# A change to a kernel

A Trainium2 kernel in raw Bass for eight cores. Each change is traced through the code before it is run; then its result is given, and at the end why.

## The inputs

From the reference program:

~~~python
kernel_name = 'mk_seq_preln_d1_jaxref_2048_43f538'
~~~

The reference program's inputs, by name, type and shape, before any split over the cores:

~~~text
L0_attn_x: float32 [4, 2048, 2048]
L0_attn_w_dq: float32 [2048, 768]
L0_attn_g_q: float32 [768]
L0_attn_w_uq: float32 [768, 3072]
L0_attn_w_dkv: float32 [2048, 512]
L0_attn_w_kr: float32 [2048, 64]
L0_attn_g_kv: float32 [512]
L0_attn_w_uk: float32 [512, 2048]
L0_attn_w_uv: float32 [512, 2048]
L0_attn_w_o: float32 [2048, 2048]
L0_ffn_wq_gate: int32 [5632, 2048]
L0_ffn_s_gate: float32 [5632]
L0_ffn_wq_up: int32 [5632, 2048]
L0_ffn_s_up: float32 [5632]
L0_ffn_wq_down: int32 [2048, 5632]
L0_ffn_s_down: float32 [2048]
~~~

## The kernel

This version passes the check below. Parts that the changes do not touch are left out, as marked.

~~~python
import math
import numpy as np
import ml_dtypes
import concourse.bass as bass
import concourse.mybir as mybir
from concourse.bass_utils import run_bass_kernel_spmd
F32 = mybir.dt.float32
BF16 = mybir.dt.bfloat16
I32 = mybir.dt.int32
AF = mybir.ActivationFunctionType
ALU = mybir.AluOpType
AX = mybir.AxisListType
S = 2048
DM = 2048
H = 16
NOPE = 128
RD = 64
VD = 128
QL = 768
KVL = 512
HID = 5632
NQ = 1024
HG = 4
NGRP = 4
SLOT_K = (8, 16)
SCALE = float(1.0 / math.sqrt(192.0))
LN_EPS = 1e-5
RMS_EPS = 1e-6
MAGIC = 8388608.0
WP = S + NQ
C_HI = 6.28125
C_MID = float(np.float32(2 * np.pi - C_HI))
C_LO = float(np.float64(2 * np.pi) - np.float64(C_HI) - np.float64(np.float32(C_MID)))
INV2PI = float(1.0 / (2 * np.pi))
LOG1E4_32 = float(np.log(10000.0) / 32.0)
class Count:
    def __init__(self, nc, name, table):
        self.guard = nc.semaphore(name)
        self.h = self.guard.__enter__()
        self.name, self.table, self.n = name, table, 0
    def up(self, *key, by=1):
        self.n += by
        self.table[(self.name,) + key] = self.n
        return self.h, by
    def dma(self, *key):
        return self.up(*key, by=16)
    def at(self, *key):
        return self.h, self.table.get((self.name,) + key, 1)
    def now(self):
        return self.h, self.n
class Alloc:
    def __init__(self, nc):
        self.nc = nc
        self.guards = {}
        self.order = {}
        self.k = 0
    def put(self, name, g):
        t = g.__enter__()
        self.guards[name] = g
        self.order[name] = self.k
        self.k += 1
        return t
    def sb(self, name, shape, dt, side=None):
        return self.put(name, self.nc.sbuf_tensor("%s__%d" % (name, self.k), shape, dt, side=side))
    def ps(self, name, shape):
        return self.put(name, self.nc.psum_tensor("%s__%d" % (name, self.k), shape, F32))
    def free(self, *names):
        for name in sorted(names, key=lambda n: -self.order[n]):
            self.guards.pop(name).__exit__(None, None, None)
            self.order.pop(name)
class Mem:
    pass
def dram(nc):
    d = Mem()
    def inp(name, shape, dt=F32):
        return nc.dram_tensor(name, shape, dt, kind="ExternalInput").ap()
    d.x_full = inp("x_full", [S, DM])
    d.x_q = inp("x_q", [NQ, DM])
# ... lines 79 to 88 left out
    d.w_o = inp("w_o", [H * VD, DM])
    d.wq_gate = inp("wq_gate", [HID, DM], I32)
    d.s_gate_t = inp("s_gate_t", [128, 44])
    d.wq_up = inp("wq_up", [HID, DM], I32)
    d.s_up_t = inp("s_up_t", [128, 44])
    d.wq_down = inp("wq_down", [DM, HID], I32)
    d.s_down_r = inp("s_down_r", [1, DM])
    d.y_out = nc.dram_tensor("y", [NQ, DM], F32, kind="ExternalOutput").ap()
    d.g_scr = nc.dram_tensor("g_scr", [HID, DM], BF16, kind="Internal").ap()
    d.u_scr = nc.dram_tensor("u_scr", [HID, DM], BF16, kind="Internal").ap()
    d.d_scr = nc.dram_tensor("d_scr", [DM, HID], BF16, kind="Internal").ap()
    d.x1_scr = nc.dram_tensor("x1_scr", [NQ, DM], F32, kind="Internal").ap()
    return d
def memory(nc):
    al, m = Alloc(nc), Mem()
    m.al = al
    sb, ps = al.sb, al.ps
    m.ones_col = sb("ones_col", [128, 1], BF16)
    m.ones_cf = sb("ones_cf", [128, 1], F32)
    m.epsln = sb("epsln", [128, 1], F32)
    m.epsrms = sb("epsrms", [128, 1], F32)
    m.ones_mat = sb("ones_mat", [128, 128], BF16)
    m.ones_rf = sb("ones_rf", [1, 128], F32)
    m.ones_rb = sb("ones_rb", [1, 512], BF16)
    m.sgate_c = sb("sgate_c", [128, 44], F32)
    m.sup_c = sb("sup_c", [128, 44], F32)
    m.gq_c = sb("gq_c", [128, 6], F32)
    m.gkv_c = sb("gkv_c", [128, 4], F32)
    m.gmeta_sb = sb("gmeta_sb", [1, 2], F32)
    m.gcol = sb("gcol", [128, 2], F32)
# ... lines 119 to 182 left out
    m.ctx = sb("ctx", [128, 16, NQ], BF16, side="right")
# ... lines 184 to 204 left out
    m.wo_sb = sb("wo_sb", [128, 16, DM], BF16, side="right")
    m.h2T = sb("h2T", [128, 16, NQ], BF16)
    m.xqst = sb("xqst", [128, 2, DM], F32, side="right")
    m.x1st = sb("x1st", [128, 2, DM], F32, side="right")
    m.h2st = sb("h2st", [128, 2, DM], BF16, side="right")
    m.sqstf = sb("sqstf", [128, DM], F32, side="right")
    m.st1f = sb("st1f", [128, 8], F32, side="right")
    m.ps_f = [ps("ps_f%d" % i, [128, 512]) for i in range(4)]
    al.free("ps_f3", "ps_f2", "ps_f1", "ps_f0")
    al.free("st1f", "sqstf", "h2st", "x1st", "xqst")
    al.free("wo_sb")
    al.free("ctx")
    m.sdbc = sb("sdbc", [128, DM], F32)
    m.nact = sb("nact", [1, NQ], BF16)
    m.x1r = sb("x1r", [128, 2, 512], F32)
    m.y1 = sb("y1", [128, 2, 512], F32)
    m.sdrow = sb("sdrow", [1, DM], F32)
    m.act_sb = sb("act_sb", [128, 44, NQ], BF16, side="right")
    m.slab = [sb("slab0", [128, 16, 512], BF16, side="right"),
              sb("slab1", [128, 16, 512], BF16, side="right")]
    m.gate_sb = sb("gate_sb", [128, 8, 512], BF16, side="right")
    m.dslab = [sb("dslab0", [128, 4, 512], BF16, side="right"),
               sb("dslab1", [128, 4, 512], BF16, side="right")]
    m.ps_g = [ps("ps_g0", [128, 512]), ps("ps_g1", [128, 512])]
    m.ps_u = [ps("ps_u0", [128, 512]), ps("ps_u1", [128, 512])]
    m.ps_as = ps("ps_as", [1, 1024])
    m.ps_sd = ps("ps_sd", [128, 512])
    al.free("ps_sd", "ps_as", "ps_u1", "ps_u0", "ps_g1", "ps_g0")
    m.ps_d = [ps("ps_d%d" % i, [128, 512]) for i in range(8)]
    return m
class Signals:
    def __init__(self, nc, table):
        def c(name):
            return Count(nc, name, table)
        self.pe, self.dve, self.act, self.pool = c("pe_done"), c("dve_done"), c("act_done"), c("pool_done")
        self.small = c("small_in")
        self.x_in = [c("x_in0"), c("x_in1")]
        self.turned = [c("turned0"), c("turned1")]
        self.weight_in = c("weight_in")
        self.weight0_in = c("weight0_in")
        self.cast_out = c("cast_out")
        self.moved = c("moved")
        self.x1_out = [c("x1_out0"), c("x1_out1")]
        self.slab_in = [c("slab_in0"), c("slab_in1")]
        self.dslab_in = [c("dslab_in0"), c("dslab_in1")]
        self.x1_in = [c("x1_in0"), c("x1_in1")]
        self.y_out = [c("y_out0"), c("y_out1")]
    def leave(self):
        every = [self.pe, self.dve, self.act, self.pool, self.small, *self.x_in, *self.turned, self.weight_in,
                 self.weight0_in, self.cast_out, self.moved, *self.x1_out, *self.slab_in, *self.dslab_in,
                 *self.x1_in, *self.y_out]
        for c in reversed(every):
            c.guard.__exit__(None, None, None)
def is_masked(sl, kc):
    return sl == 0 or kc >= 8
def sync_program(e, d, m, s):
# ... lines 261 to 266 left out
        src = d.x_full[w * 512:(w + 1) * 512, :] if w < 4 else d.x_q[(w - 4) * 512:(w - 3) * 512, :]
# ... lines 268 to 287 left out
    e.wait_ge(*s.pe.at("attention", NGRP - 1))
    e.wait_ge(*s.dve.at("ctx", NGRP - 1))
    e.wait_ge(*s.act.at("exp all", NGRP - 1))
    for tt in range(8):
        b = tt % 2
        if tt >= 2:
            e.wait_ge(*s.dve.at("x1", tt - 2, 3))
        e.dma_start(out=m.xqst[:, b:b + 1, :], in_=d.x_q[tt * 128:(tt + 1) * 128, :]).then_inc(*s.x_in[b].dma("ln2", tt))
        e.wait_ge(*s.dve.at("x1", tt, 3))
        e.dma_start(out=d.x1_scr[tt * 128:(tt + 1) * 128, :], in_=m.x1st[:, b:b + 1, :]).then_inc(*s.x1_out[b].dma(tt))
        e.wait_ge(*s.act.at("ln2 h", tt))
        e.dma_start(out=m.h2T[:, :, tt * 128:(tt + 1) * 128], in_=m.h2st[:, b:b + 1, :],
                    transpose=True).then_inc(*s.turned[b].dma("ln2", tt))
    e.dma_start(out=m.sdrow[:, :], in_=d.s_down_r).then_inc(*s.small.dma("s_down"))
    e.wait_ge(*s.dve.at("s_down"))
    for b in range(2):
        e.wait_ge(*s.x1_out[b].at(6 + b))
        e.wait_ge(*s.turned[b].at("ln2", 6 + b))
    e.wait_ge(*s.cast_out.at(NGRP - 1))
    for sec in range(11):
        for which in range(2):
            src = d.g_scr if which == 0 else d.u_scr
            if sec:
                e.wait_ge(*s.pe.at("gate up", sec - 1, which))
            e.dma_start(out=m.slab[which][:, :, :], in_=src[sec * 512:(sec + 1) * 512, :],
                        transpose=True).then_inc(*s.slab_in[which].dma(sec))
    for ds in range(4):
        for sec in range(11):
            i = ds * 11 + sec
            b = sec % 2
            if ds or sec >= 2:
                p = (ds, sec - 2) if sec >= 2 else (ds - 1, 10 if b == 0 else 9)
                e.wait_ge(*s.pe.at("down", *p))
            e.dma_start(out=m.dslab[b][:, :, :], in_=d.d_scr[ds * 512:(ds + 1) * 512, sec * 512:(sec + 1) * 512],
                        transpose=True).then_inc(*s.dslab_in[b].dma(i))
        for tt in range(8):
            b = tt % 2
            if ds or tt >= 2:
                p = (ds, tt - 2) if tt >= 2 else (ds - 1, 6 + b)
                e.wait_ge(*s.dve.at("y", *p))
            e.dma_start(out=m.x1r[:, b:b + 1, :],
                        in_=d.x1_scr[tt * 128:(tt + 1) * 128, ds * 512:(ds + 1) * 512]).then_inc(*s.x1_in[b].dma(ds, tt))
            e.wait_ge(*s.dve.at("y", ds, tt))
            e.dma_start(out=d.y_out[tt * 128:(tt + 1) * 128, ds * 512:(ds + 1) * 512],
                        in_=m.y1[:, b:b + 1, :]).then_inc(*s.y_out[b].dma(ds, tt))
    for b in range(2):
        e.wait_ge(*s.y_out[b].at(3, 6 + b))
def gpsimd_program(e, d, m, s):
    e.iota(m.iota_pq[:, :], [[-1, 512]], base=0, channel_multiplier=1,
           allow_small_or_imprecise_dtypes=True).then_inc(*s.pool.up("iota rows"))
    e.iota(m.invfr[:, :], [[0, 1]], base=0, channel_multiplier=1,
# ... lines 339 to 350 left out
    for g in range(NGRP):
# ... lines 352 to 361 left out
        e.wait_ge(*s.pe.at("norms", g))
        pieces = []
        for j in range(4):
            pieces.append((d.g_scr[j * 1408:(j + 1) * 1408, :], d.wq_gate[j * 1408:(j + 1) * 1408, :]))
            pieces.append((d.u_scr[j * 1408:(j + 1) * 1408, :], d.wq_up[j * 1408:(j + 1) * 1408, :]))
            pieces.append((d.d_scr[j * 512:(j + 1) * 512, :], d.wq_down[j * 512:(j + 1) * 512, :]))
        for dst, src in pieces[3 * g:3 * g + 3]:
            e.dma_start(out=dst, in_=src).then_inc(*s.cast_out.dma(g))
    e.wait_ge(*s.pe.at("attention", NGRP - 1))
    e.wait_ge(*s.dve.at("ctx", NGRP - 1))
    e.wait_ge(*s.act.at("exp all", NGRP - 1))
    e.dma_start(out=m.wo_sb[:, 0:8, :], in_=d.w_o[0:1024, :].rearrange("(c p) f -> p c f", p=128)).then_inc(*s.weight_in.dma("o 0"))
    e.dma_start(out=m.wo_sb[:, 8:16, :], in_=d.w_o[1024:2048, :].rearrange("(c p) f -> p c f", p=128)).then_inc(*s.weight_in.dma("o 1"))
def tensor_program(t, d, m, s):
# ... lines 376 to 385 left out
        ps = m.ps_c if w < 4 else m.ps_c2
# ... lines 387 to 511 left out
    t.wait_ge(*s.dve.at("ctx", NGRP - 1))
    t.wait_ge(*s.weight_in.at("o 1"))
    for tt in range(8):
        for ds in range(4):
            if tt:
                t.wait_ge(*s.dve.at("x1", tt - 1, ds))
            for c in range(16):
                i = t.matmul(m.ps_f[ds][:, :], m.ctx[:, c:c + 1, tt * 128:(tt + 1) * 128],
                             m.wo_sb[:, c:c + 1, ds * 512:(ds + 1) * 512], start=(c == 0), stop=(c == 15))
            i.then_inc(*pe.up("o", tt, ds))
    t.wait_ge(*s.small.at("s_down"))
    t.wait_ge(*s.dve.at("ln2 shift", 7))
    for j in range(4):
        if j:
            t.wait_ge(*s.dve.at("s_down piece", j - 1))
        t.matmul(m.ps_sd[:, :], m.ones_rf[0:1, 0:128], m.sdrow[0:1, j * 512:(j + 1) * 512],
                 start=True, stop=True).then_inc(*pe.up("s_down", j))
    for b in range(2):
        t.wait_ge(*s.turned[b].at("ln2", 6 + b))
    for sec in range(11):
        for which in range(2):
            t.wait_ge(*s.slab_in[which].at(sec))
            for hcl in range(4):
                hc = sec * 4 + hcl
                for nt in range(2):
                    pp = (m.ps_g if which == 0 else m.ps_u)[nt]
                    if hc:
                        t.wait_ge(*(s.act.at("silu", hc - 1, nt) if which == 0 else s.dve.at("act", hc - 1, nt)))
                    for c in range(16):
                        i = t.matmul(pp[:, :], m.slab[which][:, c:c + 1, hcl * 128:(hcl + 1) * 128],
                                     m.h2T[:, c:c + 1, nt * 512:(nt + 1) * 512], start=(c == 0), stop=(c == 15))
                    last = hcl == 3 and nt == 1
                    i.then_inc(*(pe.up("gate up", sec, which) if last else pe.up("gate" if which == 0 else "up", hc, nt)))
                    if which == 1:
                        t.wait_ge(*s.dve.at("act", hc, nt))
                        i = t.matmul(m.ps_as[0:1, nt * 512:(nt + 1) * 512], m.ones_col[:, 0:1],
                                     m.act_sb[:, hc:hc + 1, nt * 512:(nt + 1) * 512], start=(hc == 0), stop=(hc == 43))
                        if hc == 43:
                            i.then_inc(*pe.up("act sums", nt))
    t.wait_ge(*s.act.at("act sums"))
    for ds in range(4):
        for sec in range(11):
            t.wait_ge(*s.dslab_in[sec % 2].at(ds * 11 + sec))
            for j in range(4):
                hc = sec * 4 + j
                for tt in range(8):
                    if hc == 0 and ds:
                        t.wait_ge(*s.dve.at("y", ds - 1, tt))
                    i = t.matmul(m.ps_d[tt][:, :], m.act_sb[:, hc:hc + 1, tt * 128:(tt + 1) * 128],
                                 m.dslab[sec % 2][:, j:j + 1, :], start=(hc == 0), stop=False)
            i.then_inc(*pe.up("down", ds, sec))
        for tt in range(8):
            t.matmul(m.ps_d[tt][:, :], m.nact[0:1, tt * 128:(tt + 1) * 128], m.ones_rb[0:1, :],
                     start=False, stop=True).then_inc(*pe.up("down sum", ds, tt))
def score_index(g, sl, hl, kc):
    return (g * HG * sum(SLOT_K)) + sl * HG * SLOT_K[0] + hl * SLOT_K[sl] + kc
def vector_program(v, d, m, s):
    dve = s.dve
    def after():
        if dve.n:
            v.wait_ge(*dve.now())
    for tile, value in ((m.ones_col, 1.0), (m.ones_cf, 1.0), (m.epsln, LN_EPS), (m.epsrms, RMS_EPS), (m.kmaxn, 0.0),
                        (m.ones_mat, 1.0), (m.ones_rb, 1.0), (m.ones_rf, 1.0)):
# ... lines 575 to 577 left out
    for i in range(2):
# ... lines 579 to 593 left out
    for part in (C_HI, C_MID, C_LO):
        after()
        v.tensor_scalar(m.rt_t1[:, :], m.rt_k[:, :], part, None, ALU.mult).then_inc(*dve.up("part"))
# ... lines 597 to 772 left out
    for tt in range(8):
        b = tt % 2
        for ds in range(4):
            v.wait_ge(*s.pe.at("o", tt, ds))
            v.wait_ge(*s.x_in[b].at("ln2", tt))
            if tt >= 2:
                v.wait_ge(*s.x1_out[b].at(tt - 2))
                v.wait_ge(*s.act.at("ln2 h", tt - 2))
            after()
            v.tensor_add(m.x1st[:, b:b + 1, ds * 512:(ds + 1) * 512], m.ps_f[ds][:, :],
                         m.xqst[:, b:b + 1, ds * 512:(ds + 1) * 512]).then_inc(*dve.up("x1", tt, ds))
        if tt:
            v.wait_ge(*s.act.at("ln2 h", tt - 1))
        ln_stats(m.st1f, m.x1st[:, b:b + 1, :], "ln2", tt)
    for j in range(4):
        v.wait_ge(*s.pe.at("s_down", j))
        after()
        v.tensor_copy(m.sdbc[:, j * 512:(j + 1) * 512],
                      m.ps_sd[:, :]).then_inc(*(dve.up("s_down") if j == 3 else dve.up("s_down piece", j)))
    for b in range(2):
        v.wait_ge(*s.turned[b].at("ln2", 6 + b))
        v.wait_ge(*s.x1_out[b].at(6 + b))
    for hc in range(44):
        for nt in range(2):
            sec, last = hc // 4, hc % 4 == 3 and nt == 1
            v.wait_ge(*(s.pe.at("gate up", sec, 1) if last else s.pe.at("up", hc, nt)))
            v.wait_ge(*s.act.at("silu", hc, nt))
            gi = (hc % 4) * 2 + nt
            after()
            v.scalar_tensor_tensor(m.act_sb[:, hc:hc + 1, nt * 512:(nt + 1) * 512], m.ps_u[nt][:, :], m.sup_c[:, hc:hc + 1],
                                   m.gate_sb[:, gi:gi + 1, :], ALU.mult, ALU.mult).then_inc(*dve.up("act", hc, nt))
    for ds in range(4):
        for tt in range(8):
            b = tt % 2
            v.wait_ge(*s.pe.at("down sum", ds, tt))
            v.wait_ge(*s.x1_in[b].at(ds, tt))
            if ds or tt >= 2:
                p = (ds, tt - 2) if tt >= 2 else (ds - 1, 6 + b)
                v.wait_ge(*s.y_out[b].at(*p))
            after()
            v.tensor_mul(m.y1[:, b:b + 1, :], m.ps_d[tt][:, :], m.sdbc[:, ds * 512:(ds + 1) * 512]).then_inc(*dve.up("scaled", ds, tt))
            after()
            v.tensor_add(m.y1[:, b:b + 1, :], m.y1[:, b:b + 1, :], m.x1r[:, b:b + 1, :]).then_inc(*dve.up("y", ds, tt))
def scalar_program(a, d, m, s):
    act = s.act
    def after():
        if act.n:
            a.wait_ge(*act.now())
# ... lines 821 to 828 left out
    def ln(st, sq, xa, ha, key, i):
        after()
        a.activation(sq, xa, AF.Square, accum_out=st[:, 1:2]).then_inc(*act.up(key + " squares", i))
        a.wait_ge(*s.dve.at(key + " var", i))
        after()
        a.activation(st[:, 5:6], st[:, 3:4], AF.Sqrt, bias=m.epsln[:, 0:1]).then_inc(*act.up(key + " dev", i))
        a.wait_ge(*s.dve.at(key + " shift", i))
        after()
        if i >= 2:
            a.wait_ge(*s.turned[i % 2].at(key, i - 2))
        a.activation(ha, xa, AF.Identity, bias=st[:, 7:8], scale=st[:, 6:7]).then_inc(*act.up(key + " h", i))
# ... lines 840 to 846 left out
        ps = m.ps_c if w < 4 else m.ps_c2
# ... lines 848 to 898 left out
    for tt in range(8):
        b = tt % 2
        a.wait_ge(*s.dve.at("ln2 sum", tt))
        ln(m.st1f, m.sqstf[:, :], m.x1st[:, b:b + 1, :], m.h2st[:, b:b + 1, :], "ln2", tt)
    for b in range(2):
        a.wait_ge(*s.turned[b].at("ln2", 6 + b))
        a.wait_ge(*s.x1_out[b].at(6 + b))
    for sec in range(11):
        for hcl in range(4):
            hc = sec * 4 + hcl
            for nt in range(2):
                a.wait_ge(*(s.pe.at("gate up", sec, 0) if hcl == 3 and nt == 1 else s.pe.at("gate", hc, nt)))
                if sec:
                    a.wait_ge(*s.dve.at("act", hc - 4, nt))
                gi = hcl * 2 + nt
                after()
                a.activation(m.gate_sb[:, gi:gi + 1, :], (m.ps_g[nt])[:, :], AF.Silu,
                             scale=m.sgate_c[:, hc:hc + 1]).then_inc(*act.up("silu", hc, nt))
    for nt in range(2):
        a.wait_ge(*s.pe.at("act sums", nt))
    after()
    a.activation(m.nact[0:1, :], m.ps_as[0:1, :], AF.Copy, scale=-128.0).then_inc(*act.up("act sums"))
def lay_out(table):
    nc = bass.Bass("TRN2", target_bir_lowering=False)
    d, m, s = dram(nc), memory(nc), Signals(nc, table)
    with nc.Block() as block:
        block.sync(lambda e: sync_program(e, d, m, s))
        block.tensor(lambda e: tensor_program(e, d, m, s))
        block.vector(lambda e: vector_program(e, d, m, s))
        block.scalar(lambda e: scalar_program(e, d, m, s))
        block.gpsimd(lambda e: gpsimd_program(e, d, m, s))
    s.leave()
    return nc
def build_nc():
    table = {}
    lay_out(table)
    return lay_out(table)
_cache = {}
def kernel(**inputs):
    f = lambda k: np.ascontiguousarray(np.asarray(inputs[k], dtype=np.float32))
    x = f("L0_attn_x")
    w = {
# ... lines 941 to 951 left out
        "s_down_r": np.ascontiguousarray(f("L0_ffn_s_down").reshape(1, DM)),
        "wq_gate": np.ascontiguousarray(np.asarray(inputs["L0_ffn_wq_gate"], dtype=np.int32)),
        "wq_up": np.ascontiguousarray(np.asarray(inputs["L0_ffn_wq_up"], dtype=np.int32)),
        "wq_down": np.ascontiguousarray(np.asarray(inputs["L0_ffn_wq_down"], dtype=np.int32)),
# ... lines 956 to 983 left out
~~~

## The check

Each version is built for the chip and then run in the instruction-level simulator with its race detector on. The run must end, and the outputs must be finite and agree with the reference within bounds. A version can fail by a data race, a semaphore race, a deadlock, NaN or inf, wrong values, a read of memory that it has not written, or a refusal by the build. The simulator fills memory that was never written with NaN and refuses most reads of bytes that still belong to an earlier tile.

## Change 1, to the kernel above

~~~diff
--- before.py
+++ after.py
@@ -28,6 +28,11 @@
 RMS_EPS = 1e-6
 MAGIC = 8388608.0
 WP = S + NQ
+NH = HID // 128
+TOP = 229344
+STG = 3
+RING = 6
+AHEAD = 4
 C_HI = 6.28125
 C_MID = float(np.float32(2 * np.pi - C_HI))
 C_LO = float(np.float64(2 * np.pi) - np.float64(C_HI) - np.float64(np.float32(C_MID)))
@@ -44,6 +49,8 @@
         return self.h, by
     def dma(self, *key):
         return self.up(*key, by=16)
+    def also(self, *key):
+        self.table[(self.name,) + key] = self.n
     def at(self, *key):
         return self.h, self.table.get((self.name,) + key, 1)
     def now(self):
@@ -87,16 +94,13 @@
     d.w_uk = inp("w_uk", [KVL, H * NOPE])
     d.w_uv = inp("w_uv", [KVL, H * VD])
     d.w_o = inp("w_o", [H * VD, DM])
-    d.wq_gate = inp("wq_gate", [HID, DM], I32)
-    d.s_gate_t = inp("s_gate_t", [128, 44])
-    d.wq_up = inp("wq_up", [HID, DM], I32)
-    d.s_up_t = inp("s_up_t", [128, 44])
-    d.wq_down = inp("wq_down", [DM, HID], I32)
-    d.s_down_r = inp("s_down_r", [1, DM])
+    d.wg = inp("wg", [NH, 128, DM], I32)
+    d.s_gate_t = inp("s_gate_t", [128, NH])
+    d.wu = inp("wu", [NH, 128, DM], I32)
+    d.s_up_t = inp("s_up_t", [128, NH])
+    d.wd = inp("wd", [4, 11, 128, 2048], I32)
+    d.s_down_b = inp("s_down_b", [128, DM])
     d.y_out = nc.dram_tensor("y", [NQ, DM], F32, kind="ExternalOutput").ap()
-    d.g_scr = nc.dram_tensor("g_scr", [HID, DM], BF16, kind="Internal").ap()
-    d.u_scr = nc.dram_tensor("u_scr", [HID, DM], BF16, kind="Internal").ap()
-    d.d_scr = nc.dram_tensor("d_scr", [DM, HID], BF16, kind="Internal").ap()
     d.x1_scr = nc.dram_tensor("x1_scr", [NQ, DM], F32, kind="Internal").ap()
     return d
 def memory(nc):
@@ -109,12 +113,14 @@
     m.epsrms = sb("epsrms", [128, 1], F32)
     m.ones_mat = sb("ones_mat", [128, 128], BF16)
     m.ones_rf = sb("ones_rf", [1, 128], F32)
-    m.ones_rb = sb("ones_rb", [1, 512], BF16)
     m.sgate_c = sb("sgate_c", [128, 44], F32)
     m.sup_c = sb("sup_c", [128, 44], F32)
     m.gq_c = sb("gq_c", [128, 6], F32)
     m.gkv_c = sb("gkv_c", [128, 4], F32)
+    m.iden = sb("iden", [128, 128], BF16)
+    m.idif = sb("idif", [128, 128], F32)
     m.gmeta_sb = sb("gmeta_sb", [1, 2], F32)
+    m.st2 = [sb("st2%d" % i, [128, 32], F32) for i in range(2)]
     m.gcol = sb("gcol", [128, 2], F32)
     m.iota_pq = sb("iota_pq", [128, 512], F32)
     m.kmaxn = sb("kmaxn", [1, 16], F32)
@@ -202,36 +208,32 @@
             "sqs", "vtok", "kno", "qpe_ext", "q_no")
     al.free("wuv0_sb", "wuk0_sb", "wuq0_sb")
     al.free("kpe_sq", "kpe_ext", "kvT", "cq_sb", "masks")
-    m.wo_sb = sb("wo_sb", [128, 16, DM], BF16, side="right")
-    m.h2T = sb("h2T", [128, 16, NQ], BF16)
-    m.xqst = sb("xqst", [128, 2, DM], F32, side="right")
-    m.x1st = sb("x1st", [128, 2, DM], F32, side="right")
-    m.h2st = sb("h2st", [128, 2, DM], BF16, side="right")
-    m.sqstf = sb("sqstf", [128, DM], F32, side="right")
-    m.st1f = sb("st1f", [128, 8], F32, side="right")
-    m.ps_f = [ps("ps_f%d" % i, [128, 512]) for i in range(4)]
-    al.free("ps_f3", "ps_f2", "ps_f1", "ps_f0")
-    al.free("st1f", "sqstf", "h2st", "x1st", "xqst")
-    al.free("wo_sb")
-    al.free("ctx")
-    m.sdbc = sb("sdbc", [128, DM], F32)
-    m.nact = sb("nact", [1, NQ], BF16)
-    m.x1r = sb("x1r", [128, 2, 512], F32)
-    m.y1 = sb("y1", [128, 2, 512], F32)
-    m.sdrow = sb("sdrow", [1, DM], F32)
-    m.act_sb = sb("act_sb", [128, 44, NQ], BF16, side="right")
-    m.slab = [sb("slab0", [128, 16, 512], BF16, side="right"),
-              sb("slab1", [128, 16, 512], BF16, side="right")]
-    m.gate_sb = sb("gate_sb", [128, 8, 512], BF16, side="right")
-    m.dslab = [sb("dslab0", [128, 4, 512], BF16, side="right"),
-               sb("dslab1", [128, 4, 512], BF16, side="right")]
-    m.ps_g = [ps("ps_g0", [128, 512]), ps("ps_g1", [128, 512])]
-    m.ps_u = [ps("ps_u0", [128, 512]), ps("ps_u1", [128, 512])]
-    m.ps_as = ps("ps_as", [1, 1024])
-    m.ps_sd = ps("ps_sd", [128, 512])
-    al.free("ps_sd", "ps_as", "ps_u1", "ps_u0", "ps_g1", "ps_g0")
-    m.ps_d = [ps("ps_d%d" % i, [128, 512]) for i in range(8)]
+    second_memory(nc, m)
     return m
+def second_memory(nc, m):
+    def at(name, shape, dt, top_kb):
+        return nc.alloc_sbuf_tensor_at(name, shape, dt, offset=TOP - top_kb * 1024)
+    m.wo_sb = at("wo_sb", [128, 16, DM], BF16, 96)
+    m.act_sb = at("act_sb", [128, NH, NQ], BF16, 96)
+    m.sdbc = at("sdbc", [128, DM], F32, 8)
+    m.h2T = at("h2T", [128, 16, NQ], BF16, 128)
+    m.stg = [at("stg%d" % i, [128, 2048], I32, 152 - 8 * i) for i in range(STG)]
+    m.ring = [at("ring%d" % i, [128, 2048], BF16, 176 - 4 * i) for i in range(RING)]
+    m.x1t = [at("x1t%d" % i, [128, DM], F32, 192 - 8 * i) for i in range(2)]
+    m.x1r = [at("x1r%d" % i, [128, 512], F32, 192 - 2 * i) for i in range(4)]
+    m.y1 = [at("y1%d" % i, [128, 512], F32, 184 - 2 * i) for i in range(4)]
+    m.h2 = [at("h2%d" % i, [128, DM], BF16, 200 - 4 * i) for i in range(2)]
+    m.gate = [at("gate%d" % i, [128, NQ], BF16, 204 - 2 * i) for i in range(2)]
+    al = m.al
+    m.ps_o = [al.ps("ps_o%d" % i, [128, 512]) for i in range(6)]
+    m.ps_t = al.put("ps_t", nc.psum_tensor("ps_t__h2", [128, 16, 128], BF16))
+    al.free("ps_t", *["ps_o%d" % i for i in range(6)])
+    m.ps_gate, m.ps_up = [], []
+    for i in range(2):
+        m.ps_gate.append(al.ps("ps_gate%d" % i, [128, 1024]))
+        m.ps_up.append(al.ps("ps_up%d" % i, [128, 1024]))
+    al.free("ps_gate0", "ps_gate1", "ps_up0", "ps_up1")
+    m.ps_y = [al.ps("ps_y%d" % i, [128, 512]) for i in range(8)]
 class Signals:
     def __init__(self, nc, table):
         def c(name):
@@ -242,17 +244,16 @@
         self.turned = [c("turned0"), c("turned1")]
         self.weight_in = c("weight_in")
         self.weight0_in = c("weight0_in")
-        self.cast_out = c("cast_out")
+        self.wo_in = [c("wo_in%d" % i) for i in range(4)]
         self.moved = c("moved")
         self.x1_out = [c("x1_out0"), c("x1_out1")]
-        self.slab_in = [c("slab_in0"), c("slab_in1")]
-        self.dslab_in = [c("dslab_in0"), c("dslab_in1")]
-        self.x1_in = [c("x1_in0"), c("x1_in1")]
-        self.y_out = [c("y_out0"), c("y_out1")]
+        self.stg_in = [c("stg_in%d" % i) for i in range(STG)]
+        self.s_down_in = c("s_down_in")
+        self.x1_in = [c("x1_in%d" % i) for i in range(4)]
+        self.y_out = [c("y_out%d" % i) for i in range(4)]
     def leave(self):
         every = [self.pe, self.dve, self.act, self.pool, self.small, *self.x_in, *self.turned, self.weight_in,
-                 self.weight0_in, self.cast_out, self.moved, *self.x1_out, *self.slab_in, *self.dslab_in,
-                 *self.x1_in, *self.y_out]
+                 self.weight0_in, *self.wo_in, self.moved, *self.x1_out, *self.stg_in, self.s_down_in, *self.x1_in, *self.y_out]
         for c in reversed(every):
             c.guard.__exit__(None, None, None)
 def is_masked(sl, kc):
@@ -285,56 +286,12 @@
         for hl in range(HG):
             e.wait_ge(*s.dve.at("bound", g, hl))
             e.dma_start(out=m.qpe_ext[64:65, hl * NQ:(hl + 1) * NQ], in_=m.bnd_row[0:1, :]).then_inc(*s.moved.dma("bound", g, hl))
-    e.wait_ge(*s.pe.at("attention", NGRP - 1))
-    e.wait_ge(*s.dve.at("ctx", NGRP - 1))
-    e.wait_ge(*s.act.at("exp all", NGRP - 1))
-    for tt in range(8):
-        b = tt % 2
-        if tt >= 2:
-            e.wait_ge(*s.dve.at("x1", tt - 2, 3))
-        e.dma_start(out=m.xqst[:, b:b + 1, :], in_=d.x_q[tt * 128:(tt + 1) * 128, :]).then_inc(*s.x_in[b].dma("ln2", tt))
-        e.wait_ge(*s.dve.at("x1", tt, 3))
-        e.dma_start(out=d.x1_scr[tt * 128:(tt + 1) * 128, :], in_=m.x1st[:, b:b + 1, :]).then_inc(*s.x1_out[b].dma(tt))
-        e.wait_ge(*s.act.at("ln2 h", tt))
-        e.dma_start(out=m.h2T[:, :, tt * 128:(tt + 1) * 128], in_=m.h2st[:, b:b + 1, :],
-                    transpose=True).then_inc(*s.turned[b].dma("ln2", tt))
-    e.dma_start(out=m.sdrow[:, :], in_=d.s_down_r).then_inc(*s.small.dma("s_down"))
-    e.wait_ge(*s.dve.at("s_down"))
-    for b in range(2):
-        e.wait_ge(*s.x1_out[b].at(6 + b))
-        e.wait_ge(*s.turned[b].at("ln2", 6 + b))
-    e.wait_ge(*s.cast_out.at(NGRP - 1))
-    for sec in range(11):
-        for which in range(2):
-            src = d.g_scr if which == 0 else d.u_scr
-            if sec:
-                e.wait_ge(*s.pe.at("gate up", sec - 1, which))
-            e.dma_start(out=m.slab[which][:, :, :], in_=src[sec * 512:(sec + 1) * 512, :],
-                        transpose=True).then_inc(*s.slab_in[which].dma(sec))
-    for ds in range(4):
-        for sec in range(11):
-            i = ds * 11 + sec
-            b = sec % 2
-            if ds or sec >= 2:
-                p = (ds, sec - 2) if sec >= 2 else (ds - 1, 10 if b == 0 else 9)
-                e.wait_ge(*s.pe.at("down", *p))
-            e.dma_start(out=m.dslab[b][:, :, :], in_=d.d_scr[ds * 512:(ds + 1) * 512, sec * 512:(sec + 1) * 512],
-                        transpose=True).then_inc(*s.dslab_in[b].dma(i))
-        for tt in range(8):
-            b = tt % 2
-            if ds or tt >= 2:
-                p = (ds, tt - 2) if tt >= 2 else (ds - 1, 6 + b)
-                e.wait_ge(*s.dve.at("y", *p))
-            e.dma_start(out=m.x1r[:, b:b + 1, :],
-                        in_=d.x1_scr[tt * 128:(tt + 1) * 128, ds * 512:(ds + 1) * 512]).then_inc(*s.x1_in[b].dma(ds, tt))
-            e.wait_ge(*s.dve.at("y", ds, tt))
-            e.dma_start(out=d.y_out[tt * 128:(tt + 1) * 128, ds * 512:(ds + 1) * 512],
-                        in_=m.y1[:, b:b + 1, :]).then_inc(*s.y_out[b].dma(ds, tt))
-    for b in range(2):
-        e.wait_ge(*s.y_out[b].at(3, 6 + b))
+    sync_second(e, d, m, s)
 def gpsimd_program(e, d, m, s):
     e.iota(m.iota_pq[:, :], [[-1, 512]], base=0, channel_multiplier=1,
            allow_small_or_imprecise_dtypes=True).then_inc(*s.pool.up("iota rows"))
+    e.iota(m.idif[:, :], [[-1, 128]], base=0, channel_multiplier=1,
+           allow_small_or_imprecise_dtypes=True).then_inc(*s.pool.up("iota identity"))
     e.iota(m.invfr[:, :], [[0, 1]], base=0, channel_multiplier=1,
            allow_small_or_imprecise_dtypes=True).then_inc(*s.pool.up("iota freq"))
     e.iota(m.rt_ang[:, 0:S], [[1, S]], base=0, channel_multiplier=0,
@@ -359,19 +316,7 @@
                     .rearrange("(c p) f -> p c f", p=128)).then_inc(*count.dma("uk", g))
         e.dma_start(out=wuv[:, :, :], in_=d.w_uv[:, g * HG * VD:(g + 1) * HG * VD]
                     .rearrange("(c p) f -> p c f", p=128)).then_inc(*count.dma("uv", g))
-        e.wait_ge(*s.pe.at("norms", g))
-        pieces = []
-        for j in range(4):
-            pieces.append((d.g_scr[j * 1408:(j + 1) * 1408, :], d.wq_gate[j * 1408:(j + 1) * 1408, :]))
-            pieces.append((d.u_scr[j * 1408:(j + 1) * 1408, :], d.wq_up[j * 1408:(j + 1) * 1408, :]))
-            pieces.append((d.d_scr[j * 512:(j + 1) * 512, :], d.wq_down[j * 512:(j + 1) * 512, :]))
-        for dst, src in pieces[3 * g:3 * g + 3]:
-            e.dma_start(out=dst, in_=src).then_inc(*s.cast_out.dma(g))
-    e.wait_ge(*s.pe.at("attention", NGRP - 1))
-    e.wait_ge(*s.dve.at("ctx", NGRP - 1))
-    e.wait_ge(*s.act.at("exp all", NGRP - 1))
-    e.dma_start(out=m.wo_sb[:, 0:8, :], in_=d.w_o[0:1024, :].rearrange("(c p) f -> p c f", p=128)).then_inc(*s.weight_in.dma("o 0"))
-    e.dma_start(out=m.wo_sb[:, 8:16, :], in_=d.w_o[1024:2048, :].rearrange("(c p) f -> p c f", p=128)).then_inc(*s.weight_in.dma("o 1"))
+    gpsimd_second(e, d, m, s)
 def tensor_program(t, d, m, s):
     pe = s.pe
     t.wait_ge(*s.small.at("constants"))
@@ -509,60 +454,7 @@
                                      start=(k1 == 0), stop=(k1 == nk - 1))
                         last = sl == 1 and hl == HG - 1 and k1 == nk - 1
                         i.then_inc(*(pe.up("attention", g) if last else pe.up("values", i1)))
-    t.wait_ge(*s.dve.at("ctx", NGRP - 1))
-    t.wait_ge(*s.weight_in.at("o 1"))
-    for tt in range(8):
-        for ds in range(4):
-            if tt:
-                t.wait_ge(*s.dve.at("x1", tt - 1, ds))
-            for c in range(16):
-                i = t.matmul(m.ps_f[ds][:, :], m.ctx[:, c:c + 1, tt * 128:(tt + 1) * 128],
-                             m.wo_sb[:, c:c + 1, ds * 512:(ds + 1) * 512], start=(c == 0), stop=(c == 15))
-            i.then_inc(*pe.up("o", tt, ds))
-    t.wait_ge(*s.small.at("s_down"))
-    t.wait_ge(*s.dve.at("ln2 shift", 7))
-    for j in range(4):
-        if j:
-            t.wait_ge(*s.dve.at("s_down piece", j - 1))
-        t.matmul(m.ps_sd[:, :], m.ones_rf[0:1, 0:128], m.sdrow[0:1, j * 512:(j + 1) * 512],
-                 start=True, stop=True).then_inc(*pe.up("s_down", j))
-    for b in range(2):
-        t.wait_ge(*s.turned[b].at("ln2", 6 + b))
-    for sec in range(11):
-        for which in range(2):
-            t.wait_ge(*s.slab_in[which].at(sec))
-            for hcl in range(4):
-                hc = sec * 4 + hcl
-                for nt in range(2):
-                    pp = (m.ps_g if which == 0 else m.ps_u)[nt]
-                    if hc:
-                        t.wait_ge(*(s.act.at("silu", hc - 1, nt) if which == 0 else s.dve.at("act", hc - 1, nt)))
-                    for c in range(16):
-                        i = t.matmul(pp[:, :], m.slab[which][:, c:c + 1, hcl * 128:(hcl + 1) * 128],
-                                     m.h2T[:, c:c + 1, nt * 512:(nt + 1) * 512], start=(c == 0), stop=(c == 15))
-                    last = hcl == 3 and nt == 1
-                    i.then_inc(*(pe.up("gate up", sec, which) if last else pe.up("gate" if which == 0 else "up", hc, nt)))
-                    if which == 1:
-                        t.wait_ge(*s.dve.at("act", hc, nt))
-                        i = t.matmul(m.ps_as[0:1, nt * 512:(nt + 1) * 512], m.ones_col[:, 0:1],
-                                     m.act_sb[:, hc:hc + 1, nt * 512:(nt + 1) * 512], start=(hc == 0), stop=(hc == 43))
-                        if hc == 43:
-                            i.then_inc(*pe.up("act sums", nt))
-    t.wait_ge(*s.act.at("act sums"))
-    for ds in range(4):
-        for sec in range(11):
-            t.wait_ge(*s.dslab_in[sec % 2].at(ds * 11 + sec))
-            for j in range(4):
-                hc = sec * 4 + j
-                for tt in range(8):
-                    if hc == 0 and ds:
-                        t.wait_ge(*s.dve.at("y", ds - 1, tt))
-                    i = t.matmul(m.ps_d[tt][:, :], m.act_sb[:, hc:hc + 1, tt * 128:(tt + 1) * 128],
-                                 m.dslab[sec % 2][:, j:j + 1, :], start=(hc == 0), stop=False)
-            i.then_inc(*pe.up("down", ds, sec))
-        for tt in range(8):
-            t.matmul(m.ps_d[tt][:, :], m.nact[0:1, tt * 128:(tt + 1) * 128], m.ones_rb[0:1, :],
-                     start=False, stop=True).then_inc(*pe.up("down sum", ds, tt))
+    tensor_second(t, d, m, s)
 def score_index(g, sl, hl, kc):
     return (g * HG * sum(SLOT_K)) + sl * HG * SLOT_K[0] + hl * SLOT_K[sl] + kc
 def vector_program(v, d, m, s):
@@ -571,10 +463,12 @@
         if dve.n:
             v.wait_ge(*dve.now())
     for tile, value in ((m.ones_col, 1.0), (m.ones_cf, 1.0), (m.epsln, LN_EPS), (m.epsrms, RMS_EPS), (m.kmaxn, 0.0),
-                        (m.ones_mat, 1.0), (m.ones_rb, 1.0), (m.ones_rf, 1.0)):
+                        (m.ones_mat, 1.0), (m.ones_rf, 1.0)):
         after()
         v.memset(tile[:, :], value).then_inc(*dve.up("ones"))
     v.wait_ge(*s.pool.at("iota"))
+    after()
+    v.tensor_scalar(m.iden[:, :], m.idif[:, :], 0.0, None, ALU.is_equal).then_inc(*dve.up("identity"))
     for i in range(2):
         v.wait_ge(*s.pe.at("positions", i))
         after()
@@ -770,49 +664,7 @@
                 gh = g * HG + hl
                 v.scalar_tensor_tensor(m.ctx[:, gh:gh + 1, qs:qs + 512], m.ps_cx[hl % 2][:, :], 1.0, m.rec_sb[:, :],
                                        ALU.mult, ALU.mult).then_inc(*(dve.up("ctx", g) if last else dve.up("ctx", g, sl, hl)))
-    for tt in range(8):
-        b = tt % 2
-        for ds in range(4):
-            v.wait_ge(*s.pe.at("o", tt, ds))
-            v.wait_ge(*s.x_in[b].at("ln2", tt))
-            if tt >= 2:
-                v.wait_ge(*s.x1_out[b].at(tt - 2))
-                v.wait_ge(*s.act.at("ln2 h", tt - 2))
-            after()
-            v.tensor_add(m.x1st[:, b:b + 1, ds * 512:(ds + 1) * 512], m.ps_f[ds][:, :],
-                         m.xqst[:, b:b + 1, ds * 512:(ds + 1) * 512]).then_inc(*dve.up("x1", tt, ds))
-        if tt:
-            v.wait_ge(*s.act.at("ln2 h", tt - 1))
-        ln_stats(m.st1f, m.x1st[:, b:b + 1, :], "ln2", tt)
-    for j in range(4):
-        v.wait_ge(*s.pe.at("s_down", j))
-        after()
-        v.tensor_copy(m.sdbc[:, j * 512:(j + 1) * 512],
-                      m.ps_sd[:, :]).then_inc(*(dve.up("s_down") if j == 3 else dve.up("s_down piece", j)))
-    for b in range(2):
-        v.wait_ge(*s.turned[b].at("ln2", 6 + b))
-        v.wait_ge(*s.x1_out[b].at(6 + b))
-    for hc in range(44):
-        for nt in range(2):
-            sec, last = hc // 4, hc % 4 == 3 and nt == 1
-            v.wait_ge(*(s.pe.at("gate up", sec, 1) if last else s.pe.at("up", hc, nt)))
-            v.wait_ge(*s.act.at("silu", hc, nt))
-            gi = (hc % 4) * 2 + nt
-            after()
-            v.scalar_tensor_tensor(m.act_sb[:, hc:hc + 1, nt * 512:(nt + 1) * 512], m.ps_u[nt][:, :], m.sup_c[:, hc:hc + 1],
-                                   m.gate_sb[:, gi:gi + 1, :], ALU.mult, ALU.mult).then_inc(*dve.up("act", hc, nt))
-    for ds in range(4):
-        for tt in range(8):
-            b = tt % 2
-            v.wait_ge(*s.pe.at("down sum", ds, tt))
-            v.wait_ge(*s.x1_in[b].at(ds, tt))
-            if ds or tt >= 2:
-                p = (ds, tt - 2) if tt >= 2 else (ds - 1, 6 + b)
-                v.wait_ge(*s.y_out[b].at(*p))
-            after()
-            v.tensor_mul(m.y1[:, b:b + 1, :], m.ps_d[tt][:, :], m.sdbc[:, ds * 512:(ds + 1) * 512]).then_inc(*dve.up("scaled", ds, tt))
-            after()
-            v.tensor_add(m.y1[:, b:b + 1, :], m.y1[:, b:b + 1, :], m.x1r[:, b:b + 1, :]).then_inc(*dve.up("y", ds, tt))
+    vector_second(v, d, m, s)
 def scalar_program(a, d, m, s):
     act = s.act
     def after():
@@ -896,28 +748,231 @@
                     a.activation(m.p_sb[:, kc % 3:kc % 3 + 1, :], m.ps_sT[kc % 2][:, :], AF.Exp,
                                  scale=SCALE).then_inc(*act.up("exp", it))
         act.table[("act_done", "exp all", g)] = act.n
+    scalar_second(a, d, m, s)
+def ring_free(s, i):
+    return s.pe.at("used", i - RING)
+def sync_second(e, d, m, s):
+    e.wait_ge(*s.pe.at("attention", NGRP - 1))
+    e.wait_ge(*s.dve.at("ctx", NGRP - 1))
+    e.wait_ge(*s.act.at("exp all", NGRP - 1))
+    def weights(i):
+        if i >= STG:
+            e.wait_ge(*s.dve.at("cast", i - STG))
+        if i < 2 * NH:
+            src = (d.wg if i % 2 == 0 else d.wu)[i // 2, :, :]
+        else:
+            src = d.wd[(i - 2 * NH) // 11, (i - 2 * NH) % 11, :, :]
+        e.dma_start(out=m.stg[i % STG][:, :], in_=src).then_inc(*s.stg_in[i % STG].dma(i))
     for tt in range(8):
         b = tt % 2
-        a.wait_ge(*s.dve.at("ln2 sum", tt))
-        ln(m.st1f, m.sqstf[:, :], m.x1st[:, b:b + 1, :], m.h2st[:, b:b + 1, :], "ln2", tt)
-    for b in range(2):
-        a.wait_ge(*s.turned[b].at("ln2", 6 + b))
-        a.wait_ge(*s.x1_out[b].at(6 + b))
-    for sec in range(11):
-        for hcl in range(4):
-            hc = sec * 4 + hcl
-            for nt in range(2):
-                a.wait_ge(*(s.pe.at("gate up", sec, 0) if hcl == 3 and nt == 1 else s.pe.at("gate", hc, nt)))
-                if sec:
-                    a.wait_ge(*s.dve.at("act", hc - 4, nt))
-                gi = hcl * 2 + nt
-                after()
-                a.activation(m.gate_sb[:, gi:gi + 1, :], (m.ps_g[nt])[:, :], AF.Silu,
-                             scale=m.sgate_c[:, hc:hc + 1]).then_inc(*act.up("silu", hc, nt))
-    for nt in range(2):
-        a.wait_ge(*s.pe.at("act sums", nt))
-    after()
-    a.activation(m.nact[0:1, :], m.ps_as[0:1, :], AF.Copy, scale=-128.0).then_inc(*act.up("act sums"))
+        if tt >= 2:
+            e.wait_ge(*s.act.at("ln2 h", tt - 2))
+            e.wait_ge(*s.x1_out[b].at(tt - 2))
+        e.dma_start(out=m.x1t[b][:, :], in_=d.x_q[tt * 128:(tt + 1) * 128, :]).then_inc(*s.x_in[b].dma("ln2", tt))
+        if tt < AHEAD:
+            weights(tt)
+    for i in range(AHEAD, 2 * NH + 44):
+        weights(i)
+def gpsimd_second(e, d, m, s):
+    e.wait_ge(*s.pe.at("attention", NGRP - 1))
+    e.wait_ge(*s.dve.at("ctx", NGRP - 1))
+    e.wait_ge(*s.act.at("exp all", NGRP - 1))
+    for ds in range(4):
+        e.dma_start(out=m.wo_sb[:, :, ds * 512:(ds + 1) * 512],
+                    in_=d.w_o[:, ds * 512:(ds + 1) * 512].rearrange("(c p) f -> p c f", p=128)).then_inc(*s.wo_in[ds].dma("o"))
+    for tt in range(8):
+        e.wait_ge(*s.dve.at("x1", tt, 3))
+        e.dma_start(out=d.x1_scr[tt * 128:(tt + 1) * 128, :], in_=m.x1t[tt % 2][:, :]).then_inc(*s.x1_out[tt % 2].dma(tt))
+    e.wait_ge(*s.pe.at("o", 7, 3))
+    e.dma_start(out=m.sdbc[:, :], in_=d.s_down_b).then_inc(*s.s_down_in.dma("s_down"))
+    e.wait_ge(*s.x1_out[0].at(6))
+    e.wait_ge(*s.x1_out[1].at(7))
+    e.wait_ge(*s.act.at("ln2 h", 7))
+    for ds in range(4):
+        for tt in range(8):
+            i = ds * 8 + tt
+            b = i % 4
+            if i >= 4:
+                e.wait_ge(*s.dve.at("y", i - 4))
+                e.dma_start(out=d.y_out[((i - 4) % 8) * 128:((i - 4) % 8 + 1) * 128, (i - 4) // 8 * 512:((i - 4) // 8 + 1) * 512],
+                            in_=m.y1[b][:, :]).then_inc(*s.y_out[b].dma(i - 4))
+            e.dma_start(out=m.x1r[b][:, :],
+                        in_=d.x1_scr[tt * 128:(tt + 1) * 128, ds * 512:(ds + 1) * 512]).then_inc(*s.x1_in[b].dma(i))
+    for i in range(28, 32):
+        b = i % 4
+        e.wait_ge(*s.dve.at("y", i))
+        e.dma_start(out=d.y_out[(i % 8) * 128:(i % 8 + 1) * 128, 1536:2048], in_=m.y1[b][:, :]).then_inc(*s.y_out[b].dma(i))
+    for i in range(28, 32):
+        e.wait_ge(*s.y_out[i % 4].at(i))
+def o_bank(tt, ds):
+    return (tt * 4 + ds + 4) % 6
+def tensor_second(t, d, m, s):
+    pe = s.pe
+    def turn(tt):
+        t.wait_ge(*s.act.at("ln2 h", tt))
+        if tt:
+            t.wait_ge(*s.dve.at("h2T", tt - 1))
+            t.wait_ge(*s.act.at("h2T", tt - 1))
+        for c in range(16):
+            i = t.transpose(m.ps_t[:, c, :], m.h2[tt % 2][:, c * 128:(c + 1) * 128], m.iden[:, :])
+            if c in (7, 15):
+                i.then_inc(*pe.up("h2 turned", tt, c // 8))
+    t.wait_ge(*s.dve.at("ctx", NGRP - 1))
+    for tt in range(8):
+        for ds in range(4):
+            if tt == 0:
+                t.wait_ge(*s.wo_in[ds].at("o"))
+            n = tt * 4 + ds
+            if n >= 6:
+                t.wait_ge(*s.dve.at("x1", (n - 6) // 4, (n - 6) % 4))
+            for c in range(16):
+                i = t.matmul(m.ps_o[o_bank(tt, ds)][:, :], m.ctx[:, c:c + 1, tt * 128:(tt + 1) * 128],
+                             m.wo_sb[:, c:c + 1, ds * 512:(ds + 1) * 512], start=(c == 0), stop=(c == 15))
+            i.then_inc(*pe.up("o", tt, ds))
+        if tt:
+            turn(tt - 1)
+    def gate_up(hc, which, nt):
+        g = 2 * hc + which
+        pp = (m.ps_up if which else m.ps_gate)[hc % 2]
+        for c in range(16):
+            i = t.matmul(pp[:, nt * 512:(nt + 1) * 512], m.ring[g % RING][:, c * 128:(c + 1) * 128],
+                         m.h2T[:, c:c + 1, nt * 512:(nt + 1) * 512], start=(c == 0), stop=(c == 15))
+        return i
+    t.wait_ge(*s.dve.at("h2T", 3))
+    t.wait_ge(*s.act.at("h2T", 3))
+    t.wait_ge(*s.dve.at("x1", 7, 3))
+    for which in range(2):
+        t.wait_ge(*s.dve.at("cast", which))
+        gate_up(0, which, 0)
+    turn(7)
+    t.wait_ge(*s.dve.at("h2T", 7))
+    t.wait_ge(*s.act.at("h2T", 7))
+    for hc in range(NH):
+        for which in range(2):
+            g = 2 * hc + which
+            if hc:
+                t.wait_ge(*s.dve.at("cast", g))
+            if hc >= 2:
+                t.wait_ge(*(s.dve.at("act", hc - 2) if which else s.act.at("silu", hc - 2)))
+            for nt in range(1 if hc == 0 else 0, 2):
+                i = gate_up(hc, which, nt)
+            i.then_inc(*pe.up("gate up", hc, which))
+            pe.also("used", g)
+    for ds in range(4):
+        g0 = 2 * NH + ds * 11
+        def part(s0, s1, tt):
+            for sec in range(s0, s1):
+                for j in range(4):
+                    hc = sec * 4 + j
+                    i = t.matmul(m.ps_y[tt][:, :], m.act_sb[:, hc:hc + 1, tt * 128:(tt + 1) * 128],
+                                 m.ring[(g0 + sec) % RING][:, j * 512:(j + 1) * 512], start=(hc == 0), stop=(hc == NH - 1))
+            return i
+        t.wait_ge(*s.dve.at("cast", g0))
+        t.wait_ge(*s.dve.at("cast", g0 + 1))
+        for tt in range(8):
+            if ds:
+                t.wait_ge(*s.dve.at("y", (ds - 1) * 8 + tt))
+            elif tt == 0:
+                t.wait_ge(*s.dve.at("act", NH - 2))
+            elif tt == 4:
+                t.wait_ge(*s.dve.at("act", NH - 1))
+            i = part(0, 2, tt)
+        i.then_inc(*pe.up("used", g0))
+        pe.also("used", g0 + 1)
+        for sec in range(2, 9):
+            t.wait_ge(*s.dve.at("cast", g0 + sec))
+            for j in range(4):
+                hc = sec * 4 + j
+                for tt in range(8):
+                    i = t.matmul(m.ps_y[tt][:, :], m.act_sb[:, hc:hc + 1, tt * 128:(tt + 1) * 128],
+                                 m.ring[(g0 + sec) % RING][:, j * 512:(j + 1) * 512], start=False, stop=False)
+            i.then_inc(*pe.up("used", g0 + sec))
+        t.wait_ge(*s.dve.at("cast", g0 + 9))
+        t.wait_ge(*s.dve.at("cast", g0 + 10))
+        for tt in range(8):
+            part(9, 11, tt).then_inc(*pe.up("y", ds * 8 + tt))
+        pe.also("used", g0 + 9)
+        pe.also("used", g0 + 10)
+def vector_second(v, d, m, s):
+    dve = s.dve
+    def cast(i):
+        v.wait_ge(*s.stg_in[i % STG].at(i))
+        if i >= RING:
+            v.wait_ge(*ring_free(s, i))
+        v.tensor_scalar(m.ring[i % RING][:, :], m.stg[i % STG][:, :], -128.0, None, ALU.add).then_inc(*dve.up("cast", i))
+    v.wait_ge(*s.act.at("exp all", NGRP - 1))
+    for tt in range(8):
+        b = tt % 2
+        st = m.st2[b]
+        for ds in range(4):
+            v.wait_ge(*s.pe.at("o", tt, ds))
+            if ds == 0:
+                v.wait_ge(*s.x_in[b].at("ln2", tt))
+            xp = m.x1t[b][:, ds * 512:(ds + 1) * 512]
+            v.tensor_add(xp, m.ps_o[o_bank(tt, ds)][:, :], xp).then_inc(*dve.up("x1", tt, ds))
+            v.wait_ge(*dve.now())
+            v.bn_stats(st[:, ds * 6:(ds + 1) * 6], xp).then_inc(*dve.up("x1 stats", tt, ds))
+        v.wait_ge(*dve.now())
+        v.bn_aggr(st[:, 24:26], st[:, 0:24]).then_inc(*dve.up("ln2 var", tt))
+        if tt:
+            h2t_left(v, m, s, tt - 1)
+        if tt < AHEAD:
+            cast(tt)
+        v.wait_ge(*s.act.at("ln2 dev", tt))
+        v.reciprocal(st[:, 27:28], st[:, 26:27]).then_inc(*dve.up("ln2 rdev", tt))
+        v.wait_ge(*dve.now())
+        v.tensor_scalar(st[:, 28:29], st[:, 24:25], st[:, 27:28], -1.0, ALU.mult, ALU.mult).then_inc(*dve.up("ln2 shift", tt))
+    h2t_left(v, m, s, 7)
+    for hc in range(NH):
+        for g in (2 * hc + AHEAD, 2 * hc + AHEAD + 1):
+            cast(g)
+        v.wait_ge(*s.pe.at("gate up", hc, 1))
+        v.wait_ge(*s.act.at("silu", hc))
+        v.scalar_tensor_tensor(m.act_sb[:, hc, :], m.ps_up[hc % 2][:, :], m.sup_c[:, hc:hc + 1], m.gate[hc % 2][:, :],
+                               ALU.mult, ALU.mult).then_inc(*dve.up("act", hc))
+    v.wait_ge(*s.s_down_in.at("s_down"))
+    for ds in range(4):
+        for sec in range(11):
+            i = 2 * NH + ds * 11 + sec + AHEAD
+            if i < 2 * NH + 44:
+                cast(i)
+        for tt in range(8):
+            i = ds * 8 + tt
+            b = i % 4
+            v.wait_ge(*s.pe.at("y", i))
+            if i >= 4:
+                v.wait_ge(*s.y_out[b].at(i - 4))
+            v.tensor_mul(m.y1[b][:, :], m.ps_y[tt][:, :], m.sdbc[:, ds * 512:(ds + 1) * 512]).then_inc(*dve.up("scaled", i))
+            v.wait_ge(*s.x1_in[b].at(i))
+            v.wait_ge(*dve.now())
+            v.tensor_add(m.y1[b][:, :], m.y1[b][:, :], m.x1r[b][:, :]).then_inc(*dve.up("y", i))
+def h2t_left(v, m, s, tt):
+    v.wait_ge(*s.pe.at("h2 turned", tt, 0))
+    v.tensor_copy(m.h2T[:, 0:8, tt * 128:(tt + 1) * 128], m.ps_t[:, 0:8, :]).then_inc(*s.dve.up("h2T", tt))
+def scalar_second(a, d, m, s):
+    act = s.act
+    def h2t_right(tt):
+        a.wait_ge(*s.pe.at("h2 turned", tt, 1))
+        a.activation(m.h2T[:, 8:16, tt * 128:(tt + 1) * 128], m.ps_t[:, 8:16, :], AF.Copy).then_inc(*act.up("h2T", tt))
+    for tt in range(8):
+        b = tt % 2
+        st = m.st2[b]
+        a.wait_ge(*s.dve.at("ln2 var", tt))
+        a.activation(st[:, 26:27], st[:, 25:26], AF.Sqrt, bias=m.epsln[:, 0:1]).then_inc(*act.up("ln2 dev", tt))
+        a.wait_ge(*s.dve.at("ln2 shift", tt))
+        if tt >= 2:
+            a.wait_ge(*s.pe.at("h2 turned", tt - 2, 1))
+        a.activation(m.h2[b][:, :], m.x1t[b][:, :], AF.Identity, bias=st[:, 28:29],
+                     scale=st[:, 27:28]).then_inc(*act.up("ln2 h", tt))
+        if tt:
+            h2t_right(tt - 1)
+    h2t_right(7)
+    for hc in range(NH):
+        a.wait_ge(*s.pe.at("gate up", hc, 0))
+        if hc >= 2:
+            a.wait_ge(*s.dve.at("act", hc - 2))
+        a.activation(m.gate[hc % 2][:, :], m.ps_gate[hc % 2][:, :], AF.Silu,
+                     scale=m.sgate_c[:, hc:hc + 1]).then_inc(*act.up("silu", hc))
 def lay_out(table):
     nc = bass.Bass("TRN2", target_bir_lowering=False)
     d, m, s = dram(nc), memory(nc), Signals(nc, table)
@@ -933,6 +988,12 @@
     table = {}
     lay_out(table)
     return lay_out(table)
+def up_tiles(w):
+    w = np.asarray(w, dtype=np.int32).reshape(NH, 128, 16, 128)
+    return np.ascontiguousarray(w.transpose(0, 3, 2, 1)).reshape(NH, 128, DM)
+def down_tiles(w):
+    w = np.asarray(w, dtype=np.int32).reshape(4, 512, 11, 4, 128)
+    return np.ascontiguousarray(w.transpose(0, 2, 4, 3, 1)).reshape(4, 11, 128, 2048)
 _cache = {}
 def kernel(**inputs):
     f = lambda k: np.ascontiguousarray(np.asarray(inputs[k], dtype=np.float32))
@@ -949,10 +1010,10 @@
         "g_kv_t": np.ascontiguousarray(f("L0_attn_g_kv").reshape(4, 128).T),
         "s_gate_t": np.ascontiguousarray(f("L0_ffn_s_gate").reshape(44, 128).T),
         "s_up_t": np.ascontiguousarray(f("L0_ffn_s_up").reshape(44, 128).T),
-        "s_down_r": np.ascontiguousarray(f("L0_ffn_s_down").reshape(1, DM)),
-        "wq_gate": np.ascontiguousarray(np.asarray(inputs["L0_ffn_wq_gate"], dtype=np.int32)),
-        "wq_up": np.ascontiguousarray(np.asarray(inputs["L0_ffn_wq_up"], dtype=np.int32)),
-        "wq_down": np.ascontiguousarray(np.asarray(inputs["L0_ffn_wq_down"], dtype=np.int32)),
+        "s_down_b": np.ascontiguousarray(np.broadcast_to(f("L0_ffn_s_down").reshape(1, DM), (128, DM))),
+        "wg": up_tiles(inputs["L0_ffn_wq_gate"]),
+        "wu": up_tiles(inputs["L0_ffn_wq_up"]),
+        "wd": down_tiles(inputs["L0_ffn_wq_down"]),
     }
     if "nc" not in _cache:
         _cache["nc"] = build_nc()
~~~

### Trace

1. The diff in order.
 - Constants: `NH`=44, `TOP`=229344, `STG`=3, `RING`=6, `AHEAD`=4. `Count.also` aliases the present count.
 - dram: `wg`, `wu`, `wd`, `s_down_b` replace `wq_gate`, `wq_up`, `wq_down`, `s_down_r`; the cast scratch tensors go.
 - memory: `ones_rb` goes; `iden`, `idif`, `st2` come. `second_memory` uses fixed offsets, and PSUM `ps_o` x6 + `ps_t`, then `ps_gate`/`ps_up` x2, then `ps_y` x8.
 - Signals: `wo_in`x4, `stg_in`x3, `s_down_in`, `x1_in`x4, `y_out`x4.
 - All five engine tails become `*_second`; the section-boundary waits on `x1_out` and `turned` in tensor, vector and scalar leave with the old tails.
 - Host: `up_tiles`, `down_tiles`, broadcast `s_down_b`.

2. Addresses, as KiB below `TOP`: `sdbc` 8..0, `act_sb` 96..8 (88 KiB), `wo_sb` 96..32, `h2T` 128..96, `stg` 152..128, `ring` 176..152, `x1t0` 192..184, `x1t1` 184..176, `x1r` 192..184, `y1` 184..176, `h2` 200..192, `gate` 204..200. The lowest byte is 229344-208896=20448. The constants on the left and the exact place of `ctx` are partly in left-out lines, so no total can be formed. Deliberate overlays to order: `act_sb`/`sdbc` over `wo_sb`/`ctx`, `x1r` over `x1t0`, `y1` over `x1t1`.

3. PSUM. `ps_t` is 16*128*2=4096 bytes, banks 6 and 7, beside `ps_o` in 0..5. Transposes c=0..7 fill bank 6, read by vector after `("h2 turned", tt, 0)`; c=8..15 fill bank 7, read by scalar after key 1. `turn(tt)` waits for both copies of tt-1. Can the early `gate_up(0, which, 0)` meet a reader? It writes banks 0 and 2 after `x1`(7,3), while scalar and vector may read only 6 and 7. Down banks 0..3 wait for `act` 42 and banks 4..7 for `act` 43, matching the buffer parity. These close.

4. Output projection. `o_bank` gives 4,5,0,1,2,3, and n=6 returns to bank 4 after `x1`(0,0). Could the interleave deadlock? Tensor o(tt,3) needs `x1`(tt-1,1), which vector issues before `h2t_left(tt-2)`; `turn(tt-1)` needs `ln2 h` tt-1, issued before scalar's `h2t_right(tt-2)`. Vector's `cast(3)` needs load 3, issued after `ln2 h` 1 and `cast` 0. No cycle appears.

5. Layer norm. `bn_stats` waits for the in-place add; four groups of six fill `st` 0..24, and `bn_aggr` waits before writing 24:26. `reciprocal` follows `ln2 dev`, the shift is mean*rdev*-1 after a wait, and scalar waits for `ln2 shift`. Reuse at tt+2: vector rewrites column 27 only after `ln2 dev` tt+2, later on scalar than `ln2 h` tt. `h2[b]` waits for the transposes of tt-2. Closed.

6. Ring. Gate/up: `cast(6)` at hc=1 waits for `used` 0. At hc=20, casts 44 and 45 wait for `used` 38 and 39, the tiles of hc=19. At hc=43, casts 90 and 91 are down tiles 2 and 3. In ds=0, casts 92..102 wait at most for `used` 96 (sec 8), which comes before any `y` is required. In ds=1, cast 103 waits for `used` 97, aliased to the last `y` of ds=0. In ds=3 the last cast is 131 and waits for 125. All keys are made by `up` or `also`, so the default 1 is not used for them in the second build. Staging reuse waits for `cast` i-3.

7. Values. `up_tiles` leaves [hc, p, c*128+h], matching `ring[:, c*128...]` against `h2T` block c. `down_tiles` leaves [ds, sec, p, j*512+f], matching `act_sb` block sec*4+j. The down offset -128 now enters the weights, replacing `nact`. For gate and up, normalised rows have near-zero sum, so adding -128 agrees with the former uncorrected product. bf16 holds these small integers exactly. Does `iden` read written bytes? It waits for `pool.at("iota")`, whose increment is in left-out lines; the new iota precedes the remaining ones.

8. Overlays on the right. `sdbc` over `ctx`: the load follows `wait_ge(*s.pe.at("o", 7, 3))`. `act_sb` over `wo_sb`: the first write follows `gate up` 0, later on tensor than every o matmul. `x1r` over `x1t0`: gpsimd waits for `x1_out[0]` 6, `x1_out[1]` 7 and `ln2 h` 7 first. These three hold.

9. `y1` over `x1t1`. The writer is vector: `v.tensor_mul(m.y1[b][:, :], m.ps_y[tt][:, :], ...)`. For i=0 it writes 184..182, the first 2 KiB of `x1t1`. The last readers of `x1t1` are scalar's `ln2 h` 7, ordered through tensor, and the gpsimd store `d.x1_scr[...] <- m.x1t[7 % 2]`, signalled by `x1_out[1]`. Does vector know that store has finished? Before i=0 it waits for `s_down_in` and `("y", 0)`; `y_out` is waited for only from i=4, and `v.wait_ge(*s.x1_in[b].at(i))` stands after the multiply.

10. Indirect routes. `x1_in` 0 would carry the knowledge, since gpsimd waits for `x1_out[1]` 7 before that load, but it is read one instruction late. The `sdbc` load is issued after store 7 and before the gpsimd waits on `x1_out`, so `s_down_in` shows only that the store was issued. The Trainium skill's DMA page says two DMAs through one queue are not ordered at completion: a later semaphore says nothing of an earlier transfer. Sync's waits for `x1_out` stop at tt-2=5, so `stg_in` and the casts carry nothing of store 7. The old vector tail held `v.wait_ge(*s.x1_out[b].at(6 + b))`, now removed. The DMA read of `x1t1` and the vector write of `y1[0]` stay unordered.

11. Remaining places. `y_out` and `x1_in` have one transfer in flight per semaphore: y(i) waits for `y_out` i-4, and the x1r load i waits for y(i-4). `x1_out` repeats only after sync waited for tt-2. The final four `y_out` are waited for.

12. Weighing: most reuse has an ordering chain. The one open pair is the store of `x1t[1]` for tt=7 against the first `tensor_mul` into `y1[0]`. In time the two lie far apart, so values should be right; a detector that asks for ordering should report the pair, while one that credits queue order would not. The forecast is a data race, with real doubt.

Verdict before the run: it fails with a data race (chance of passing: 42 in 100).

### Result

The version passed the check. It also gave the right result on a Trainium2 chip.

## Why change 1 passed

A near version deadlocked:

~~~text
DeadlockException: Deadlock detected!
simulate(): machine quiescent with 5 timeline(s) still parked — deadlock:
  Core 0: ACT waits for DVE, DVE waits for SP, SP waits for ACT.
  Core 0: ACT is stuck at I-15931 (EventSemaphore, just before kernel.py:965): dve_done (Sem101) is 1028 and must be >= 1031. DVE I-12975 (TensorScalarPtr, kernel.py:902) would add 1, but comes 1 instruction after I-12974, where DVE is stuck; 287 more instructions would add to it.
[cut]
~~~

From that version to this one:

~~~diff
--- before.py
+++ after.py
@@ -770,7 +770,7 @@
             e.wait_ge(*s.x1_out[b].at(tt - 2))
         e.dma_start(out=m.x1t[b][:, :], in_=d.x_q[tt * 128:(tt + 1) * 128, :]).then_inc(*s.x_in[b].dma("ln2", tt))
-        if tt < STG:
+        if tt < AHEAD:
             weights(tt)
-    for i in range(STG, 2 * NH + 44):
+    for i in range(AHEAD, 2 * NH + 44):
         weights(i)
 def gpsimd_second(e, d, m, s):
~~~

The easiest place to break is a wait cycle in the layer-norm prologue. Vector runs `cast(tt)` for `tt < AHEAD`, so at tt=3 it does `cast(3)` before `ln2 rdev` and `ln2 shift`. `cast(3)` needs load 3. Here sync issues load 3 inside its loop by `if tt < AHEAD:`, after only `ln2 h` 1, `x1_out` 1 and `cast` 0, all of which come without it.

The near version had `if tt < STG:` with STG=3, so `weights(3)` came after all eight `x1t` loads. By the code, sync stops at tt=5 on `ln2 h` 3, scalar on `ln2 shift` 3, and vector in `cast(3)`. The message fits: ACT needs `dve_done` 1031 and finds 1028, short by exactly `cast` 3, `ln2 rdev` 3 and `ln2 shift` 3. I-12975, the TensorScalarPtr one instruction after I-12974, where DVE is stuck, is likely the cast. The rule comes from code and message: one engine's program is in order, so a load must not sit behind a wait that needs its consumer.

The suspected `y1`/`x1t1` pair is likely closed by `v.wait_ge(*s.s_down_in.at("s_down"))`. The store and the `sdbc` load are both Pool DMAs. The Trainium skill's DMA page says SWDGE increments come from all 16 engines, and that within a queue a completed later descriptor means the earlier one has finished reading.

The trace in hindsight. Step 10 went wrong: "`s_down_in` shows only that the store was issued." It took the page's completion rule as covering reads too. The hazard is vector overwriting the store's source, so only the store's reads must be finished. The same page says a later completion in a queue guarantees that the earlier descriptor has finished reading, though not writing. Its counterexample, a later k = 1 DMA, is HWDGE; on SWDGE all 16 engines post.

The printed code had it: `in_=m.x1t[tt % 2][:, :]` and `out=m.sdbc[:, :]` are both issued by gpsimd in that order, each over 128 partitions, and vector waits for `s_down_in` before the first `tensor_mul`. The removed `x1_out` wait was therefore not the only order. Step 9 listed that wait, step 10 undervalued what it carries, and step 12 ranked the pair as the fault.

Step 4 was right and named the decisive place, `cast(3)` against load 3. The counts in steps 2, 4 and 6 hold on recount.

To carry over. When a buffer is overlaid on the source of an earlier DMA, ask whether a later SWDGE DMA from the same queue is waited for: per the DMA page that proves the earlier reads. When loads are prefetched between other waits, check that the producer's prologue count matches the consumer's.
